# A change to a kernel

A Trainium2 kernel in raw Bass. Each change is traced through the code before it is run; then its result is given, and at the end why.

## The inputs

From the reference program:

~~~python
kernel_name = 'mk_xattn_ffn_d1_seqx_r8_d83af4'
~~~

The reference program's inputs, by name, type and shape:

~~~text
x: float32 [64, 64, 256]
ctx_2048: float32 [64, 64, 256]
mask_BxS2_ik0: int32 [64, 64]
L0_xattn_Wq: float32 [256, 256]
L0_xattn_bq: float32 [256]
L0_xattn_Wk: float32 [256, 256]
L0_xattn_bk: float32 [256]
L0_xattn_Wv: float32 [256, 256]
L0_xattn_bv: float32 [256]
L0_xattn_Wo: float32 [256, 256]
L0_xattn_bo: float32 [256]
L0_xattn_ln_gamma: float32 [256]
L0_xattn_ln_beta: float32 [256]
L0_xattn_residual_scale: float32 []
L0_ffn_norm_w: float32 [256]
L0_ffn_w_gv: float32 [2048, 256]
L0_ffn_w_out: float32 [256, 1024]
~~~

## The kernel

This version passes the check below. Parts that the changes do not touch are left out, as marked.

~~~python
from contextlib import ExitStack
import numpy as np
import concourse.bass as bass
from concourse import mybir
ALU = mybir.AluOpType
ACT = mybir.ActivationFunctionType
AX = mybir.AxisListType
F32 = mybir.dt.float32
BF16 = mybir.dt.bfloat16
F32R = mybir.dt.float32r
I32 = mybir.dt.int32
I16 = mybir.dt.int16
P = 128
BATCH, SEQ, D = 64, 64, 256
HEADS, HD = 16, 16
HIDDEN = 1024
TOKENS = BATCH * SEQ
GROUP = 512
GROUPS = TOKENS // GROUP
TILES = GROUP // P
KC = D // P
HC = HIDDEN // P
HPC = HEADS // KC
VS = HD + 1
EPS = 1e-5
QB = 127.0
SCORE_CLIP = 50.0
EXP_HIGH = float(np.exp(np.float64(SCORE_CLIP)))
EXP_LOW = float(np.exp(np.float64(-SCORE_CLIP)))
PROBS_EPS = 1e-8
ROUND = 1.5 * 2.0 ** 23
SCORE_BANK = (0, 1, 2)
WEIGH_BANK = (1, 2, 0, 1)
X_BANK, AV_BANK, Q_BANK, O_BANK, K_BANK, V_BANK = (2, 0), (2, 0), (1, 1), (2, 0), (2, 0), (1, 2)
def nth(step, per_step, i):
    return step * per_step + i + 1
def build_program(nc, x, ctxT, maskT, wqT, wkT, wvT, woT, bqc, bkc, bvc, bo, gamma, beta, rscale,
                  norm_w, wgvT, woutT, ident, out):
    stack = ExitStack()
    with stack:
        def sb(name, shape, dtype=F32):
            return stack.enter_context(nc.sbuf_tensor(name, shape, dtype))
        def sem(name):
            return stack.enter_context(nc.semaphore(name))
# ... lines 45 to 47 left out
        w_out8 = sb("w_out8", [P, HC, D], BF16)
        wraw = sb("wraw", [P, KC, 2 * HIDDEN])
        wraw2 = sb("wraw2", [P, HC, D])
        eye = sb("eye", [P, P])
        eye16 = sb("eye16", [P, P], BF16)
# ... lines 53 to 115 left out
        h_floor = sb("h_floor", [P, TILES])
        res_t = sb("res_t", [P, TILES, D])
        z8 = sb("z8", [P, TILES, D], I16)
        z8T = sb("z8T", [P, KC, GROUP], BF16)
        sg = sb("sg", [P, 2, GROUP])
        h_t = wraw[:, 0, :].rearrange("p (b a n) -> p b a n", b=2, a=2)
        hmax = sb("hmax", [P, 2])
        hm = sb("hm", [P, 2])
        hq = sb("hq", [P, 2])
        hd = sb("hd", [P, 2])
        h8 = sb("h8", [P, 2, HIDDEN], I16)
        h8T = sb("h8T", [P, HC, P], BF16)
        y_t = wraw2[:, TILES:2 * TILES, :]
        bank = [stack.enter_context(nc.psum_tensor(f"bank{i}", [P, GROUP], F32)) for i in range(3)]
        gv_ps = stack.enter_context(nc.psum_tensor("gv_ps", [P, 2, 2, GROUP], F32))
        ffn_ps = stack.enter_context(nc.psum_tensor("ffn_ps", [P, GROUP], F32))
        x_early = [[gv_ps[:, i, c, :] for c in range(KC)] for i in (0, 1)]
        q_early = [[gv_ps[:, i, c, :] for c in range(KC)] for i in (1, 0)]
        ffn16 = ffn_ps[:, :].bitcast(BF16)
        ffn_int = ffn_ps[:, :].bitcast(I16)
        loaded_proj, loaded_rest = sem("loaded_proj"), sem("loaded_rest")
        loaded_wffn = [sem(f"loaded_wffn{part}") for part in range(KC + 1)]
        x_loaded, ctx_loaded, xb_loaded = sem("x_loaded"), sem("ctx_loaded"), sem("xb_loaded")
        chain = sem("chain")
        wsum_ready, wtot_ready, wround_ready, wtern_ready = (sem(n) for n in ("wsum_ready", "wtot_ready", "wround_ready", "wtern_ready"))
        bvrep_ready, wobv_ready = sem("bvrep_ready"), sem("wobv_ready")
        pool_set, qbd_zeroed, vbd_set, eye16_ready = sem("pool_set"), sem("qbd_zeroed"), sem("vbd_set"), sem("eye16_ready")
# ... lines 143 to 157 left out
            sem(n) for n in ("stats3_done", "mv3_done", "sq3_done", "root3_done", "norm3_ready"))
        z_ready, zmax_ready, zscale_done, cg_ready, floor_done = (
            sem(n) for n in ("z_ready", "zmax_ready", "zscale_done", "cg_ready", "floor_done"))
        z8_ready, z8T_ready, z8T_copied = (sem(n) for n in ("z8_ready", "z8T_ready", "z8T_copied"))
        res_ready, gv_ready, silu_ready, h_ready = (sem(n) for n in ("res_ready", "gv_ready", "silu_ready", "h_ready"))
        hmax_ready, hscale_done, h8_ready = (sem(n) for n in ("hmax_ready", "hscale_done", "h8_ready"))
        h8T_ready, h8T_copied, y_ps_ready, y_ready = (sem(n) for n in ("h8T_ready", "h8T_copied", "y_ps_ready", "y_ready"))
        hd_ready, norm1_ready, res_scale_ready, bounds_ready, means_ready, table_ready = (
            sem(n) for n in ("hd_ready", "norm1_ready", "res_scale_ready", "bounds_ready", "means_ready", "table_ready"))
        stored = sem("stored")
        stood_dve, stood_pool = sem("stood_dve"), sem("stood_pool")
        x_v = x.rearrange("(g t p) d -> g p t d", t=TILES, p=P)
        out_v = out.rearrange("(g t p) d -> g p t d", t=TILES, p=P)
        ctx_v = ctxT.rearrange("(c p) (g n) -> p c g n", p=P, n=GROUP)
        N_PROJ, N_REST = 6, 8
        block = stack.enter_context(nc.Block())
        def steps(eng, first_step, step):
            first_step()
            with eng.Fori(1, GROUPS - 2) as k:
                step(k, True, True, True, True)
            step(GROUPS - 2, True, True, True, False)
            step(GROUPS - 1, True, True, False, False)
            step(GROUPS, False, True, False, False)
        def starts(k):
            return isinstance(k, int) and k == 0
        def low_part(queue, whole, parts, c, done):
            queue.tensor_tensor(parts[1][:, c, :], whole[:, c, :], parts[0][:, c, :].bitcast(F32), ALU.subtract).then_inc(done, 1)
        @block.sync
        def _(sp):
            def load_x(k):
                sp.dma_start(x_t[:, :, :], x_v[k]).then_inc(x_loaded, 16)
            def load_xb(k):
                sp.dma_start(xb[:, :, :], x_v[k]).then_inc(xb_loaded, 16)
            def load_ctx(k):
                for c in range(KC):
                    sp.dma_start(ctx_t[:, c, :], ctx_v[:, c, k, :]).then_inc(ctx_loaded, 16)
# ... lines 194 to 215 left out
            def spread_q(k, c):
                sp.wait_ge(q_copied, nth(k, KC, c))
                if c == 0 and starts(k):
                    sp.wait_ge(qbd_zeroed, 1)
                elif c == 0:
                    sp.wait_ge(scores_ready, nth(k - 1, 8, 7))
                for h in range(HPC):
                    sp.dma_start(q_bd[HD * h:HD * h + HD, c, h, :],
                                 qT[HD * h:HD * h + HD, c, :]).then_inc(q_spread[c], 16)
            def store(k, t):
                sp.wait_ge(y_ready, nth(k, TILES, t))
                sp.dma_start(out_v[k - 1][:, t, :], y_t[:, t, :]).then_inc(stored, 16)
            def step(k, attend, feed, ahead, far):
                if far:
                    sp.wait_ge(xh_ready, nth(k + 1, TILES, TILES - 1))
                    load_x(k + 2)
                if ahead:
                    sp.wait_ge(ctx_split, nth(k, KC, 1))
                    load_ctx(k + 1)
                if attend and not starts(k):
                    sp.wait_ge(x1_ready, nth(k - 1, TILES, TILES - 1))
                    load_xb(k)
                for t in range(TILES):
                    if ahead and t < KC:
                        spread_q(k + 1, t)
                    if feed:
                        store(k, t)
            for c in range(KC):
                spread_q(0, c)
            steps(sp, lambda: step(0, True, False, True, True), step)
            sp.wait_ge(stored, 16 * TILES * (GROUPS + 1))
        @block.gpsimd
        def _(pool):
            def stand():
                pool.sem_inc(stood_pool, 1)
# ... lines 251 to 269 left out
            def feed_scales(k):
                tt = nc.gpsimd.tensor_tensor
                pool.wait_ge(zscale_done, nth(k, 2, 0))
                tt(cg[:, :], zd[:, :], cs[:, :], ALU.mult).then_inc(cg_ready, 1)
                pool.wait_ge(cg_ready, nth(k, 1, 0))
                tt(cg_inv[:, :], cg[:, :], c_neg[:, :], ALU.pow).then_inc(floor_done, 1)
                tt(cgo[:, :], cg[:, :], c_out[:, :], ALU.mult).then_inc(floor_done, 1)
                pool.wait_ge(floor_done, nth(k, 3, 1))
                tt(h_floor[:, :], cg_inv[:, :], c_eps[:, :], ALU.mult).then_inc(floor_done, 1)
            def down_scale(k, t):
                c = slice(t % 2, t % 2 + 1)
                pool.wait_ge(hscale_done, nth(k, 2 * TILES, 2 * t))
                nc.gpsimd.tensor_tensor(hd[:, c], hm[:, c], cgo[:, t:t + 1], ALU.mult).then_inc(hd_ready, 1)
            def tops(k):
                if not starts(k):
                    pool.wait_ge(probs_ready, nth(k - 1, 3, 2))
                    pool.wait_ge(last_probs_ready, nth(k - 1, 2, 1))
                stand()
                nc.gpsimd.tensor_copy(top[:, :], top_all[:, bass.ds(k * TILES, TILES)]).then_inc(top_ready, 1)
# ... lines 289 to 295 left out
            def split_ctx(k):
                pool.wait_ge(ctx_high, nth(k, KC, 1))
                for c in range(KC):
                    low_part(nc.gpsimd, ctx_t, ctx_2, c, ctx_split)
# ... lines 300 to 303 left out
            def residual(k):
                pool.wait_ge(xb_loaded, 16 * (k + 1))
                stand()
                for t in range(TILES):
                    ins = nc.gpsimd.tensor_tensor(xb[:, t, :], xb[:, t, :], beta_b[:, :], ALU.add)
                ins.then_inc(xb_ready, 1)
# ... lines 310 to 342 left out
            def step(k, attend, feed, ahead, far):
                if attend:
                    tops(k)
                if feed:
                    feed_norm(k)
                    feed_scales(k)
                if attend:
                    clip_last(k)
                if ahead:
                    split_ctx(k + 1)
                if far:
                    ahead_norm(k + 2)
                if feed:
                    down_scale(k, 0)
                if ahead:
                    split_x(k + 1)
                if feed:
                    down_scale(k, 1)
                if attend:
                    residual(k)
                if feed:
                    down_scale(k, 2)
                    down_scale(k, 3)
                if attend:
                    out_norm(k)
# ... lines 368 to 375 left out
            steps(pool, first_step, step)
        @block.tensor
        def _(pe):
            for done, n in ((z8T_ready, 1), (gv_ready, 16), (h8T_ready, TILES), (y_ps_ready, TILES)):
                pe.sem_inc(done, n)
            def output_bias():
                pe.wait_ge(bvrep_ready, 1)
                for c in range(KC):
                    mm = nc.tensor.matmul(ffn_ps[:, 0:D], bv_rep[:, c, :], w_o[:, c, :], start=c == 0, stop=c == KC - 1)
                mm.then_inc(wobv_ready, 1)
            def weight_sums():
                pe.wait_ge(wsum_ready, KC + 1)
# ... lines 388 to 390 left out
            def x_turn(k, c, where=None):
                if where is None:
                    where = bank[X_BANK[c]]
                    pe.wait_ge(exp_done, nth(k - 1, 8, 5 + c))
                for t in range(TILES):
                    if c == 0:
                        pe.wait_ge(xh_ready, nth(k, TILES, t))
                    mm = nc.tensor.transpose(where[:, t * P:(t + 1) * P], xh[:, t, c * P:(c + 1) * P], eye[:, :])
                mm.then_inc(xT_ready, 1)
# ... lines 400 to 406 left out
            def project(c, w, src, where, done, split=None):
                three_passes(where[:, :], lambda a, i: w[a][:, i, c * P:(c + 1) * P], lambda b, i: src[b][:, i, :], split).then_inc(done, 1)
            def q_project(k, c, where=None):
                if starts(k):
                    pe.wait_ge(x_high, KC)
                else:
                    pe.wait_ge(x_split, nth(k, KC, 1))
                if where is None:
                    where = bank[Q_BANK[c]]
                    if c == 0:
                        pe.wait_ge(av_ready, nth(k - 1, TILES, 3))
                    else:
                        pe.wait_ge(q_copied, nth(k, KC, 0))
                project(c, w_q2, xhT_2, where, q_ready, x_split if starts(k) else None)
            def k_project(k, c):
                if c == 0:
                    pe.wait_ge(ctx_split, nth(k, KC, 1))
                if not starts(k):
                    pe.wait_ge(d_ready, nth(k - 1, TILES, 2 * c + 1))
                project(c, w_k2, ctx_2, bank[K_BANK[c]], k_ready)
            def v_project(k, half):
                if half == 1:
                    pe.wait_ge(k_copied, nth(k, KC, 0))
                else:
                    pe.wait_ge(q_copied, nth(k, KC, 1))
                    if not starts(k):
                        pe.wait_ge(av_ready, nth(k - 1, TILES, 3))
                for j in range(2):
                    t = 2 * half + j
                    mm = three_passes(bank[V_BANK[half]][:, j * D:(j + 1) * D],
                                      lambda a, i: ctx_2[a][:, i, t * P:(t + 1) * P], lambda b, i: w_v2[b][:, i, :])
                mm.then_inc(v_ready, 1)
            def scores(k, u):
                t, c = divmod(u, KC)
                if u == 0:
                    pe.wait_ge(k_copied, nth(k, KC, 1))
                if u < KC:
                    pe.wait_ge(q_spread[c], 16 * HPC * (k + 1))
                if u in (1, 2):
                    pe.wait_ge(v_copied, nth(k, 2, u - 1))
                if u >= 3:
                    pe.wait_ge(exp_done, nth(k, 8, u - 3))
                for e in range(2):
                    s = 2 * t + e
                    mm = nc.tensor.matmul(bank[SCORE_BANK[u % 3]][e * SEQ:(e + 1) * SEQ, :], kT[:, c, s * SEQ:(s + 1) * SEQ],
                                          q_bd[:, c, :, s * SEQ:(s + 1) * SEQ], start=True, stop=True)
                mm.then_inc(scores_ready, 1)
            def weigh(k, t, ahead):
                if t < 3:
                    pe.wait_ge(probs_ready, nth(k, 3, t))
                else:
                    pe.wait_ge(last_probs_ready, nth(k, 2, 1))
                if t == 0:
                    pe.wait_ge(exp_done, nth(k, 8, 7))
                elif t < 3 and ahead:
                    pe.wait_ge(xT_copied, nth(k + 1, KC, t - 1))
                elif t == 3:
                    pe.wait_ge(av_ready, nth(k, TILES, 0))
                if t == 0:
                    pe.wait_ge(v_copied, nth(k, 2, 1))
                where = bank[WEIGH_BANK[t]][:, 0:2 * HPC * VS].rearrange("p (e h j) -> p e h j", e=2, h=HPC)
                for h in range(HPC):
                    for c in range(KC):
                        for half in range(2):
                            row = c * SEQ + half * 32
                            mm = nc.tensor.matmul(where[row:row + 32, :, h, :],
                                                  probs[:, c * HPC + h, t, half * 32:half * 32 + 32],
                                                  v_bd[:, t, c * HPC + h, :], start=True, stop=True, tile_position=(0, row))
                mm.then_inc(weighed, 1)
            def av_turn(k, half):
                pe.wait_ge(av_ready, nth(k, TILES, 2 * half + 1))
                for j in range(2):
                    t = 2 * half + j
                    for e in range(2):
                        where = bank[AV_BANK[half]][:, j * D:(j + 1) * D].rearrange("p (c e s) -> p e c s", c=KC, e=2)
                        mm = nc.tensor.transpose(where[:, e], av[:, t, e * HPC:(e + 1) * HPC, :].rearrange("p h d -> p (h d)"), eye[:, :])
                mm.then_inc(avT_ready, 1)
            def o_project(k, half):
                pe.wait_ge(avT_copied, nth(k, 2, half))
                for j in range(2):
                    t = 2 * half + j
                    for c in range(KC):
                        mm = nc.tensor.matmul(bank[O_BANK[half]][:, j * D:(j + 1) * D], avT[:, t, c, :], w_o[:, c, :],
                                              start=c == 0, stop=c == KC - 1)
                mm.then_inc(o_ready, 1)
            def z_turn(k):
                if isinstance(k, int) and k == 1 or not isinstance(k, int):
                    pe.wait_ge(wtern_ready, 3)
                    pe.wait_ge(eye16_ready, 1)
                pe.wait_ge(y_ready, nth(k - 1, TILES, TILES - 1))
                pe.wait_ge(z8_ready, nth(k, TILES, TILES - 1))
                for c in range(KC):
                    for t in range(TILES):
                        mm = nc.tensor.transpose(ffn16[:, c * GROUP + t * P:c * GROUP + (t + 1) * P],
                                                 z8[:, t, c * P:(c + 1) * P].bitcast(BF16), eye16[:, :])
                mm.then_inc(z8T_ready, 1)
            def gate_value(k, t):
                for half in range(2):
                    if t == 0 and half == 0:
                        pe.wait_ge(z8T_copied, nth(k, 1, 0))
                    n = 2 * t + half - 2
                    pe.wait_ge(h_ready, nth(k, 8, n) if n >= 0 else nth(k - 1, 8, 8 + n))
                    for part in (1, 0):
                        at = part * HIDDEN + half * GROUP
                        for i in range(KC):
                            mm = nc.tensor.matmul(gv_ps[:, half, part, :], z8T[:, i, t * P:(t + 1) * P],
                                                  w_gv8[:, i, at:at + GROUP], start=i == 0, stop=i == KC - 1)
                        mm.then_inc(gv_ready, 1)
            def h_turn(k, t):
                pe.wait_ge(h8_ready, nth(k, TILES, t))
                if t > 0:
                    pe.wait_ge(y_ready, nth(k, TILES, t - 1))
                for i in range(HC):
                    mm = nc.tensor.transpose(ffn16[:, i * P:(i + 1) * P], h8[:, t % 2, i * P:(i + 1) * P].bitcast(BF16), eye16[:, :])
                mm.then_inc(h8T_ready, 1)
            def down(k, t):
                pe.wait_ge(h8T_copied, nth(k, TILES, t))
                for i in range(HC):
                    mm = nc.tensor.matmul(ffn_ps[:, 0:D], h8T[:, i, :], w_out8[:, i, :], start=i == 0, stop=i == HC - 1)
                mm.then_inc(y_ps_ready, 1)
            def step(k, attend, feed, ahead, far):
                if attend:
                    for u in range(8):
                        scores(k, u)
                if feed:
                    z_turn(k)
                if ahead:
                    x_turn(k + 1, 0)
                    x_turn(k + 1, 1)
                if feed:
                    gate_value(k, 0)
                if attend:
                    weigh(k, 0, ahead)
                    weigh(k, 1, ahead)
                    weigh(k, 2, ahead)
                if feed:
                    gate_value(k, 1)
                if attend:
                    weigh(k, 3, ahead)
                    av_turn(k, 0)
                if feed:
                    h_turn(k, 0)
                    gate_value(k, 2)
                    down(k, 0)
                if attend:
                    av_turn(k, 1)
                if ahead:
                    q_project(k + 1, 0)
                if feed:
                    h_turn(k, 1)
                    gate_value(k, 3)
                    down(k, 1)
                if ahead:
                    q_project(k + 1, 1)
                if attend:
                    o_project(k, 0)
                if feed:
                    h_turn(k, 2)
                if attend:
                    o_project(k, 1)
                if feed:
                    down(k, 2)
                if ahead:
                    k_project(k + 1, 0)
                    k_project(k + 1, 1)
                if feed:
                    h_turn(k, 3)
                if ahead:
                    v_project(k + 1, 0)
                if feed:
                    down(k, 3)
                if ahead:
                    v_project(k + 1, 1)
# ... lines 580 to 610 left out
        def _(act):
            act.sem_inc(silu_ready, 8)
            act.sem_inc(h8_ready, TILES)
            act.sem_inc(z8T_copied, 1)
            act.sem_inc(h8T_copied, TILES)
            act.sem_inc(res_ready, TILES)
            def load_table(func):
                nc.scalar.activation(warm[:, :], ones[:, 0:1], func).then_inc(table_ready, 1)
            def x_norm(k, tiles):
                if tiles[0] == 0:
                    act.wait_ge(norm1_ready, nth(k, 1, 0))
                    if not starts(k):
                        act.wait_ge(xT_ready, nth(k - 1, KC, 1))
                for t in tiles:
                    nc.scalar.activation(xh[:, t, :], x_t[:, t, :], ACT.Identity, scale=rstd1[:, t:t + 1],
                                         bias=neg_m_rstd1[:, t:t + 1]).then_inc(xh_ready, 1)
# ... lines 627 to 643 left out
            def q_evac(k, c, where=None):
                act.wait_ge(q_ready, nth(k, KC, c))
                if not starts(k):
                    act.wait_ge(q_spread[c], 16 * HPC * k)
                nc.scalar.activation(qT[:, c, :], (bank[Q_BANK[c]] if where is None else where)[:, :], ACT.Identity, bias=bq_c[:, c:c + 1]).then_inc(q_copied, 1)
            def k_evac(k, c):
                act.wait_ge(k_ready, nth(k, KC, c))
                if c == 0 and not starts(k):
                    act.wait_ge(scores_ready, nth(k - 1, 8, 7))
                nc.scalar.activation(kT[:, c, :], bank[K_BANK[c]][:, :], ACT.Identity, bias=bk_c[:, c:c + 1]).then_inc(k_copied, 1)
# ... lines 654 to 664 left out
            def exps(k, u):
                t, c = divmod(u, KC)
                act.wait_ge(scores_ready, nth(k, 8, u))
                if c == 0 and not starts(k):
                    act.wait_ge(weighed, nth(k - 1, TILES, t))
                nc.scalar.activation(probs[:, c * HPC:(c + 1) * HPC, t, :],
                                     bank[SCORE_BANK[u % 3]][:, :].rearrange("p (h s) -> p h s", s=SEQ),
                                     ACT.Exp, scale=HD ** -0.5).then_inc(exp_done, 1)
            def z_evac(k):
                act.wait_ge(z8T_ready, nth(k, 1, 0))
                act.wait_ge(gv_ready, nth(k - 1, 16, 15))
                nc.scalar.activation(z8T[:, :, :].rearrange("p c n -> p (c n)"), ffn_int, ACT.Copy).then_inc(z8T_copied, 1)
            def weight_ints(part):
                act.wait_ge(wround_ready, part + 1)
                raw, to = ((wraw2[:, :, :], w_out8[:, :, :]), (wraw[:, 0, :], w_gv8[:, 0, :]), (wraw[:, 1, :], w_gv8[:, 1, :]))[part]
                nc.scalar.activation(to, raw, ACT.Copy, bias=-ROUND).then_inc(wtern_ready, 1)
            def residual(k, t):
                if t == 0:
                    act.wait_ge(res_scale_ready, nth(k - 1, 3, 2))
                    act.wait_ge(y_ready, nth(k - 1, TILES, TILES - 1))
                nc.scalar.activation(res_t[:, t, :], x1[:, t, :], ACT.Identity, scale=one_r1[:, t:t + 1],
                                     bias=neg_m_r1[:, t:t + 1]).then_inc(res_ready, 1)
            def silu(k, t):
                for half in range(2):
                    n = 2 * t + half
                    act.wait_ge(gv_ready, nth(k, 16, 2 * n))
                    if n == 0:
                        act.wait_ge(cg_ready, nth(k, 1, 0))
                    act.wait_ge(h_ready, nth(k, 8, n - 2) if n >= 2 else nth(k - 1, 8, 6 + n))
                    nc.scalar.activation(sg[:, half, :], gv_ps[:, half, 1, :], ACT.Silu, scale=cg[:, t:t + 1]).then_inc(silu_ready, 1)
            def h_quant(k, t):
                act.wait_ge(hscale_done, nth(k, 2 * TILES, 2 * t + 1))
                act.wait_ge(h8T_ready, nth(k, TILES, t - 2) if t >= 2 else nth(k - 1, TILES, 2 + t))
                nc.scalar.activation(h8[:, t % 2, :], h_t[:, t % 2, :, :].rearrange("p a b -> p (a b)"), ACT.Copy,
                                     scale=hq[:, t % 2:t % 2 + 1]).then_inc(h8_ready, 1)
            def h_evac(k, t):
                act.wait_ge(h8T_ready, nth(k, TILES, t))
                nc.scalar.activation(h8T[:, :, :].rearrange("p c n -> p (c n)"), ffn_int, ACT.Copy).then_inc(h8T_copied, 1)
            def av_evac(k, half):
                act.wait_ge(avT_ready, nth(k, 2, half))
                if half == 0 and not starts(k):
                    act.wait_ge(o_ready, nth(k - 1, 2, 1))
                nc.scalar.activation(avT[:, 2 * half:2 * half + 2, :, :].rearrange("p t c n -> p (t c n)"),
                                     bank[AV_BANK[half]][:, :], ACT.Copy).then_inc(avT_copied, 1)
            def step(k, attend, feed, ahead, far):
                if attend:
                    for u in range(8):
                        exps(k, u)
                if feed:
                    z_evac(k)
                    load_table(ACT.Silu)
                    silu(k, 0)
                if ahead:
                    x_evac(k + 1, 0)
                    x_evac(k + 1, 1)
                    ctx_highs(k + 1)
                    x_highs(k + 1)
                if feed:
                    h_quant(k, 0)
                    silu(k, 1)
                    residual(k, 0)
                if attend:
                    av_evac(k, 0)
                if feed:
                    h_evac(k, 0)
                    h_quant(k, 1)
                    silu(k, 2)
                    residual(k, 1)
                if attend:
                    av_evac(k, 1)
                if feed:
                    h_evac(k, 1)
                if ahead:
                    q_evac(k + 1, 0)
                if feed:
                    h_quant(k, 2)
                    silu(k, 3)
                if ahead:
                    q_evac(k + 1, 1)
                if ahead and feed:
                    load_table(ACT.Exp)
                if feed:
                    h_evac(k, 2)
                if feed:
                    h_quant(k, 3)
                    residual(k, 2)
                    residual(k, 3)
                if ahead:
                    k_evac(k + 1, 0)
                if far:
                    x_norm(k + 2, (0, 1))
                if ahead:
                    k_evac(k + 1, 1)
                if feed:
                    h_evac(k, 3)
                if far:
                    x_norm(k + 2, (2, 3))
                if ahead:
                    v_evac(k + 1, 0)
                    v_evac(k + 1, 1)
# ... lines 765 to 799 left out
        def _(dve):
# ... lines 801 to 806 left out
            def stand():
                dve.sem_inc(stood_dve, 1)
# ... lines 809 to 813 left out
            def ahead_stats(k):
                dve.wait_ge(x_loaded, 16 * (k + 1))
                for t in range(TILES):
                    nc.vector.bn_stats(stat1[:, t, :], x_t[:, t, :]).then_inc(stats1_done, 1)
                aggregate(k, stat1, mv1, stats1_done, mv1_done)
# ... lines 819 to 834 left out
            def clip(k, pairs):
                dve.wait_ge(top_ready, nth(k, 1, 0))
                for t in pairs:
                    dve.wait_ge(exp_done, nth(k, 8, 2 * t + 1))
                    p = probs[:, :, t, :]
                    nc.vector.tensor_scalar(p, p, top[:, t:t + 1], EXP_LOW, ALU.min, ALU.max).then_inc(
                        probs_ready if t < 3 else last_probs_ready, 1 if t < 3 else KC)
            def normalise(k, t):
                w = bank[WEIGH_BANK[t]][:, 0:HPC * 2 * VS].rearrange("p (g j) -> p g j", j=VS)
                dve.wait_ge(weighed, nth(k, TILES, t))
                nc.vector.reciprocal(zr[:, t, :], w[:, :, HD]).then_inc(zr_ready, 1)
                dve.wait_ge(zr_ready, nth(k, TILES, t))
                if t == 0 and not starts(k):
                    dve.wait_ge(avT_ready, nth(k - 1, 2, 1))
                nc.vector.scalar_tensor_tensor(
                    out=av[:, t, :, :], in0=w[:, :, 0:HD], scalar=1.0 / (1.0 + PROBS_EPS),
                    in1=zr[:, t, :].unsqueeze(2).broadcast_to([P, 2 * HPC, HD]),
                    op0=ALU.mult, op1=ALU.mult).then_inc(av_ready, 1)
            def attend_out(k):
                for t in range(TILES):
                    dve.wait_ge(o_ready, nth(k, 2, t // 2))
                    nc.vector.tensor_tensor(d_t[:, t, :], bank[O_BANK[t // 2]][:, (t % 2) * D:(t % 2 + 1) * D],
                                            bo_b[:, :], ALU.add).then_inc(d_ready, 1)
            def attend_stats(k):
                for t in range(TILES):
                    dve.wait_ge(d_ready, nth(k, TILES, t))
                    nc.vector.bn_stats(stat2[:, t, :], d_t[:, t, :]).then_inc(stats2_done, 1)
            def attend_centre(k):
                aggregate(k, stat2, mv2, stats2_done, mv2_done)
                dve.wait_ge(mv2_done, nth(k, TILES, TILES - 1))
                for t in range(TILES):
                    nc.vector.scalar_tensor_tensor(out=dg[:, t, :], in0=d_t[:, t, :], scalar=mv2[:, t, 0:1],
                                                   in1=gamma_b[:, :], op0=ALU.subtract, op1=ALU.mult).then_inc(dg_ready, 1)
# ... lines 868 to 886 left out
            def feed_quant(k):
                if not (isinstance(k, int) and k > 1):
                    dve.wait_ge(wtern_ready, 3)
                dve.wait_ge(norm3_ready, nth(k, 1, 0))
                dve.wait_ge(zmax_ready, nth(k - 1, 1, 0))
                nc.vector.scalar_tensor_tensor(out=zd[:, :], in0=zmax[:, :], scalar=1.0 / QB, in1=z_floor[:, :],
                                               op0=ALU.mult, op1=ALU.max).then_inc(zscale_done, 1)
                dve.wait_ge(zscale_done, nth(k, 2, 0))
                nc.vector.reciprocal(zq[:, :], zd[:, :]).then_inc(zscale_done, 1)
                dve.wait_ge(zscale_done, nth(k, 2, 1))
                dve.wait_ge(z8T_ready, nth(k - 1, 1, 0))
                for t in range(TILES):
                    nc.vector.tensor_scalar(z8[:, t, :], z_t[:, t, :], zq[:, t:t + 1], None, ALU.mult).then_inc(z8_ready, 1)
            def hidden(k, t):
                b = t % 2
                for half in range(2):
                    n = 2 * t + half
                    dve.wait_ge(silu_ready, nth(k, 8, n))
                    dve.wait_ge(gv_ready, nth(k, 16, 2 * n + 1))
                    if half == 0:
                        dve.wait_ge(h8_ready, nth(k, TILES, t - 2) if t >= 2 else nth(k - 1, TILES, 2 + t))
                    nc.vector.tensor_tensor(h_t[:, b, half, :], gv_ps[:, half, 0, :], sg[:, half, :], ALU.mult).then_inc(h_ready, 1)
                dve.wait_ge(h_ready, nth(k, 8, 2 * t + 1))
                nc.vector.tensor_reduce(hmax[:, b:b + 1], h_t[:, b, :, :], AX.XY, ALU.max, apply_absolute_value=True).then_inc(hmax_ready, 1)
                dve.wait_ge(hmax_ready, nth(k, TILES, t))
                if t == 0:
                    dve.wait_ge(floor_done, nth(k, 3, 2))
                c = slice(b, b + 1)
                nc.vector.tensor_scalar(hm[:, c], hmax[:, c], h_floor[:, t:t + 1], 1.0 / QB, ALU.max, ALU.mult).then_inc(hscale_done, 1)
                dve.wait_ge(hscale_done, nth(k, 2 * TILES, 2 * t))
                nc.vector.reciprocal(hq[:, c], hm[:, c]).then_inc(hscale_done, 1)
            def feed_out(k, t):
                dve.wait_ge(y_ps_ready, nth(k, TILES, t))
                dve.wait_ge(hd_ready, nth(k, TILES, t))
                dve.wait_ge(res_ready, nth(k, TILES, t))
                if t == 0:
                    dve.wait_ge(stored, 16 * TILES * k)
                nc.vector.scalar_tensor_tensor(out=y_t[:, t, :], in0=ffn_ps[:, 0:D], scalar=hd[:, t % 2:t % 2 + 1],
                                               in1=res_t[:, t, :], op0=ALU.mult, op1=ALU.add).then_inc(y_ready, 1)
            def step(k, attend, feed, ahead, far):
                if feed:
                    feed_quant(k)
                if attend:
                    clip(k, range(3))
                if far:
                    ahead_stats(k + 2)
                if feed:
                    hidden(k, 0)
                if attend:
                    normalise(k, 0)
                    normalise(k, 1)
                    normalise(k, 2)
                if feed:
                    hidden(k, 1)
                if attend:
                    normalise(k, 3)
                if feed:
                    feed_out(k, 0)
                    hidden(k, 2)
                if feed:
                    feed_out(k, 1)
                    hidden(k, 3)
                if attend:
                    attend_out(k)
                    attend_stats(k)
                if feed:
                    feed_out(k, 2)
                if attend:
                    attend_centre(k)
                    attend_residual(k)
                    feed_scale(k)
                if feed:
                    feed_out(k, 3)
            for done, n in ((h_ready, 8), (hmax_ready, TILES), (hscale_done, 2 * TILES),
                            (zscale_done, 2), (z8_ready, TILES), (y_ready, TILES)):
                dve.sem_inc(done, n)
            ahead_stats(0)
            dve.wait_ge(loaded_proj, 16 * N_PROJ)
# ... lines 965 to 1013 left out
def kernel(x, ctx_2048, mask_BxS2_ik0, L0_xattn_Wq, L0_xattn_bq, L0_xattn_Wk, L0_xattn_bk, L0_xattn_Wv,
# ... lines 1015 to 1018 left out
    def arr(a):
        return np.ascontiguousarray(np.asarray(a))
    def chunks(v):
        return arr(np.asarray(v).reshape(KC, P).T)
# ... lines 1023 to 1036 left out
    args = [nc.dram_tensor(n, a.shape, mybir.dt.from_np(a.dtype), kind="ExternalInput").ap() for n, a in arrays.items()]
    out = nc.dram_tensor("y_out", (TOKENS, D), F32, kind="ExternalOutput").ap()
# ... lines 1039 to 1042 left out
~~~

## The check

Each version is built for the chip and then run in the instruction-level simulator with its race detector on. The run must end, and the outputs must be finite and agree with the reference within bounds. A version can fail by a data race, a semaphore race, a deadlock, NaN or inf, wrong values, a read of memory that it has not written, or a refusal by the build. The simulator fills memory that was never written with NaN and refuses most reads of bytes that still belong to an earlier tile. The race detector takes semaphore waits and drains, with what follows from them, as order. Queue order serves between TensorE's matmuls and transposes, except in the row-tile case below; on another engine it does not order a compute instruction's write after an earlier compute instruction's read, whatever the distance. It also counts as data races, when nothing orders them, two engines on one PSUM bank and 32-partition quadrant, reads included; two matmuls from different row tiles of one tiling mode into one bank and quadrant; and two Pool instructions in which different Q7 cores both read or both write the same 16 partitions, the cores being counted from each operand's start partition. A wait on an engine's compute instruction covers its earlier compute instructions. Most reads of SBUF or PSUM bytes last written under another tensor's name are refused, padding included.

## Change 1, to the kernel above

~~~diff
--- before.py
+++ after.py
@@ -116,23 +116,23 @@
         h_floor = sb("h_floor", [P, TILES])
         res_t = sb("res_t", [P, TILES, D])
         z8 = sb("z8", [P, TILES, D], I16)
-        z8T = sb("z8T", [P, KC, GROUP], BF16)
+        z8Ti = sb("z8Ti", [P, TILES * KC, P], I16)
+        z8T = sb("z8T", [P, TILES * KC, P], BF16)
         sg = sb("sg", [P, 2, GROUP])
         h_t = wraw[:, 0, :].rearrange("p (b a n) -> p b a n", b=2, a=2)
         hmax = sb("hmax", [P, 2])
-        hm = sb("hm", [P, 2])
-        hq = sb("hq", [P, 2])
-        hd = sb("hd", [P, 2])
-        h8 = sb("h8", [P, 2, HIDDEN], I16)
-        h8T = sb("h8T", [P, HC, P], BF16)
+        hm = sb("hm", [P, TILES])
+        hq = sb("hq", [P, TILES])
+        hd = sb("hd", [P, TILES])
+        h8 = wraw[:, 1, 0:HIDDEN].bitcast(I16).rearrange("p (b n) -> p b n", b=2)
+        h8Ti = wraw[:, 1, HIDDEN:2 * HIDDEN].bitcast(I16).rearrange("p (b i n) -> p b i n", b=2, i=HC)
+        h8T = sb("h8T", [P, 2, HC, P], BF16)
         y_t = wraw2[:, TILES:2 * TILES, :]
         bank = [stack.enter_context(nc.psum_tensor(f"bank{i}", [P, GROUP], F32)) for i in range(3)]
         gv_ps = stack.enter_context(nc.psum_tensor("gv_ps", [P, 2, 2, GROUP], F32))
         ffn_ps = stack.enter_context(nc.psum_tensor("ffn_ps", [P, GROUP], F32))
         x_early = [[gv_ps[:, i, c, :] for c in range(KC)] for i in (0, 1)]
         q_early = [[gv_ps[:, i, c, :] for c in range(KC)] for i in (1, 0)]
-        ffn16 = ffn_ps[:, :].bitcast(BF16)
-        ffn_int = ffn_ps[:, :].bitcast(I16)
         loaded_proj, loaded_rest = sem("loaded_proj"), sem("loaded_rest")
         loaded_wffn = [sem(f"loaded_wffn{part}") for part in range(KC + 1)]
         x_loaded, ctx_loaded, xb_loaded = sem("x_loaded"), sem("ctx_loaded"), sem("xb_loaded")
@@ -158,14 +158,15 @@
             sem(n) for n in ("stats3_done", "mv3_done", "sq3_done", "root3_done", "norm3_ready"))
         z_ready, zmax_ready, zscale_done, cg_ready, floor_done = (
             sem(n) for n in ("z_ready", "zmax_ready", "zscale_done", "cg_ready", "floor_done"))
-        z8_ready, z8T_ready, z8T_copied = (sem(n) for n in ("z8_ready", "z8T_ready", "z8T_copied"))
+        z8_ready, z8T_landed, z8T_copied = (sem(n) for n in ("z8_ready", "z8T_landed", "z8T_copied"))
         res_ready, gv_ready, silu_ready, h_ready = (sem(n) for n in ("res_ready", "gv_ready", "silu_ready", "h_ready"))
         hmax_ready, hscale_done, h8_ready = (sem(n) for n in ("hmax_ready", "hscale_done", "h8_ready"))
-        h8T_ready, h8T_copied, y_ps_ready, y_ready = (sem(n) for n in ("h8T_ready", "h8T_copied", "y_ps_ready", "y_ready"))
+        h8T_landed = [sem(f"h8T_landed{b}") for b in range(2)]
+        h8T_copied, y_ps_ready, y_ready = (sem(n) for n in ("h8T_copied", "y_ps_ready", "y_ready"))
         hd_ready, norm1_ready, res_scale_ready, bounds_ready, means_ready, table_ready = (
             sem(n) for n in ("hd_ready", "norm1_ready", "res_scale_ready", "bounds_ready", "means_ready", "table_ready"))
         stored = sem("stored")
-        stood_dve, stood_pool = sem("stood_dve"), sem("stood_pool")
+        stood_dve, stood_pool, stood_sp = sem("stood_dve"), sem("stood_pool"), sem("stood_sp")
         x_v = x.rearrange("(g t p) d -> g p t d", t=TILES, p=P)
         out_v = out.rearrange("(g t p) d -> g p t d", t=TILES, p=P)
         ctx_v = ctxT.rearrange("(c p) (g n) -> p c g n", p=P, n=GROUP)
@@ -225,7 +226,19 @@
             def store(k, t):
                 sp.wait_ge(y_ready, nth(k, TILES, t))
                 sp.dma_start(out_v[k - 1][:, t, :], y_t[:, t, :]).then_inc(stored, 16)
+            def turn_z(k):
+                sp.wait_ge(z8_ready, nth(k, TILES, TILES - 1))
+                sp.wait_ge(z8T_copied, nth(k - 1, 1, 0))
+                sp.sem_inc(stood_sp, 1)
+                sp.dma_start_transpose(z8Ti[:, :, :], z8[:, :, :].rearrange("p t d -> p (t d)")).then_inc(z8T_landed, 16)
+            def turn_h(k, t):
+                sp.wait_ge(h8_ready, nth(k, TILES, t))
+                sp.wait_ge(h8T_copied, nth(k, TILES, t - 2) if t >= 2 else nth(k - 1, TILES, 2 + t))
+                sp.sem_inc(stood_sp, 1)
+                sp.dma_start_transpose(h8Ti[:, t % 2, :, :], h8[:, t % 2, :]).then_inc(h8T_landed[t % 2], 16)
             def step(k, attend, feed, ahead, far):
+                if feed:
+                    turn_z(k)
                 if far:
                     sp.wait_ge(xh_ready, nth(k + 1, TILES, TILES - 1))
                     load_x(k + 2)
@@ -235,11 +248,21 @@
                 if attend and not starts(k):
                     sp.wait_ge(x1_ready, nth(k - 1, TILES, TILES - 1))
                     load_xb(k)
-                for t in range(TILES):
-                    if ahead and t < KC:
-                        spread_q(k + 1, t)
-                    if feed:
-                        store(k, t)
+                if feed:
+                    turn_h(k, 0)
+                    turn_h(k, 1)
+                    store(k, 0)
+                    turn_h(k, 2)
+                if ahead:
+                    spread_q(k + 1, 0)
+                if feed:
+                    store(k, 1)
+                    turn_h(k, 3)
+                if ahead:
+                    spread_q(k + 1, 1)
+                if feed:
+                    store(k, 2)
+                    store(k, 3)
             for c in range(KC):
                 spread_q(0, c)
             steps(sp, lambda: step(0, True, False, True, True), step)
@@ -277,7 +300,7 @@
                 pool.wait_ge(floor_done, nth(k, 3, 1))
                 tt(h_floor[:, :], cg_inv[:, :], c_eps[:, :], ALU.mult).then_inc(floor_done, 1)
             def down_scale(k, t):
-                c = slice(t % 2, t % 2 + 1)
+                c = slice(t, t + 1)
                 pool.wait_ge(hscale_done, nth(k, 2 * TILES, 2 * t))
                 nc.gpsimd.tensor_tensor(hd[:, c], hm[:, c], cgo[:, t:t + 1], ALU.mult).then_inc(hd_ready, 1)
             def tops(k):
@@ -376,7 +399,7 @@
             steps(pool, first_step, step)
         @block.tensor
         def _(pe):
-            for done, n in ((z8T_ready, 1), (gv_ready, 16), (h8T_ready, TILES), (y_ps_ready, TILES)):
+            for done, n in ((gv_ready, 16), (y_ps_ready, TILES)):
                 pe.sem_inc(done, n)
             def output_bias():
                 pe.wait_ge(bvrep_ready, 1)
@@ -489,47 +512,30 @@
                         mm = nc.tensor.matmul(bank[O_BANK[half]][:, j * D:(j + 1) * D], avT[:, t, c, :], w_o[:, c, :],
                                               start=c == 0, stop=c == KC - 1)
                 mm.then_inc(o_ready, 1)
-            def z_turn(k):
-                if isinstance(k, int) and k == 1 or not isinstance(k, int):
-                    pe.wait_ge(wtern_ready, 3)
-                    pe.wait_ge(eye16_ready, 1)
-                pe.wait_ge(y_ready, nth(k - 1, TILES, TILES - 1))
-                pe.wait_ge(z8_ready, nth(k, TILES, TILES - 1))
-                for c in range(KC):
-                    for t in range(TILES):
-                        mm = nc.tensor.transpose(ffn16[:, c * GROUP + t * P:c * GROUP + (t + 1) * P],
-                                                 z8[:, t, c * P:(c + 1) * P].bitcast(BF16), eye16[:, :])
-                mm.then_inc(z8T_ready, 1)
             def gate_value(k, t):
                 for half in range(2):
                     if t == 0 and half == 0:
+                        if isinstance(k, int) and k == 1 or not isinstance(k, int):
+                            pe.wait_ge(wtern_ready, 3)
                         pe.wait_ge(z8T_copied, nth(k, 1, 0))
                     n = 2 * t + half - 2
                     pe.wait_ge(h_ready, nth(k, 8, n) if n >= 0 else nth(k - 1, 8, 8 + n))
                     for part in (1, 0):
                         at = part * HIDDEN + half * GROUP
                         for i in range(KC):
-                            mm = nc.tensor.matmul(gv_ps[:, half, part, :], z8T[:, i, t * P:(t + 1) * P],
+                            mm = nc.tensor.matmul(gv_ps[:, half, part, :], z8T[:, t * KC + i, :],
                                                   w_gv8[:, i, at:at + GROUP], start=i == 0, stop=i == KC - 1)
                         mm.then_inc(gv_ready, 1)
-            def h_turn(k, t):
-                pe.wait_ge(h8_ready, nth(k, TILES, t))
-                if t > 0:
-                    pe.wait_ge(y_ready, nth(k, TILES, t - 1))
-                for i in range(HC):
-                    mm = nc.tensor.transpose(ffn16[:, i * P:(i + 1) * P], h8[:, t % 2, i * P:(i + 1) * P].bitcast(BF16), eye16[:, :])
-                mm.then_inc(h8T_ready, 1)
             def down(k, t):
                 pe.wait_ge(h8T_copied, nth(k, TILES, t))
+                pe.wait_ge(y_ready, nth(k, TILES, t - 1) if t else nth(k - 1, TILES, TILES - 1))
                 for i in range(HC):
-                    mm = nc.tensor.matmul(ffn_ps[:, 0:D], h8T[:, i, :], w_out8[:, i, :], start=i == 0, stop=i == HC - 1)
+                    mm = nc.tensor.matmul(ffn_ps[:, 0:D], h8T[:, t % 2, i, :], w_out8[:, i, :], start=i == 0, stop=i == HC - 1)
                 mm.then_inc(y_ps_ready, 1)
             def step(k, attend, feed, ahead, far):
                 if attend:
                     for u in range(8):
                         scores(k, u)
-                if feed:
-                    z_turn(k)
                 if ahead:
                     x_turn(k + 1, 0)
                     x_turn(k + 1, 1)
@@ -545,7 +551,6 @@
                     weigh(k, 3, ahead)
                     av_turn(k, 0)
                 if feed:
-                    h_turn(k, 0)
                     gate_value(k, 2)
                     down(k, 0)
                 if attend:
@@ -553,15 +558,12 @@
                 if ahead:
                     q_project(k + 1, 0)
                 if feed:
-                    h_turn(k, 1)
                     gate_value(k, 3)
                     down(k, 1)
                 if ahead:
                     q_project(k + 1, 1)
                 if attend:
                     o_project(k, 0)
-                if feed:
-                    h_turn(k, 2)
                 if attend:
                     o_project(k, 1)
                 if feed:
@@ -569,8 +571,6 @@
                 if ahead:
                     k_project(k + 1, 0)
                     k_project(k + 1, 1)
-                if feed:
-                    h_turn(k, 3)
                 if ahead:
                     v_project(k + 1, 0)
                 if feed:
@@ -611,8 +611,6 @@
         def _(act):
             act.sem_inc(silu_ready, 8)
             act.sem_inc(h8_ready, TILES)
-            act.sem_inc(z8T_copied, 1)
-            act.sem_inc(h8T_copied, TILES)
             act.sem_inc(res_ready, TILES)
             def load_table(func):
                 nc.scalar.activation(warm[:, :], ones[:, 0:1], func).then_inc(table_ready, 1)
@@ -670,10 +668,6 @@
                 nc.scalar.activation(probs[:, c * HPC:(c + 1) * HPC, t, :],
                                      bank[SCORE_BANK[u % 3]][:, :].rearrange("p (h s) -> p h s", s=SEQ),
                                      ACT.Exp, scale=HD ** -0.5).then_inc(exp_done, 1)
-            def z_evac(k):
-                act.wait_ge(z8T_ready, nth(k, 1, 0))
-                act.wait_ge(gv_ready, nth(k - 1, 16, 15))
-                nc.scalar.activation(z8T[:, :, :].rearrange("p c n -> p (c n)"), ffn_int, ACT.Copy).then_inc(z8T_copied, 1)
             def weight_ints(part):
                 act.wait_ge(wround_ready, part + 1)
                 raw, to = ((wraw2[:, :, :], w_out8[:, :, :]), (wraw[:, 0, :], w_gv8[:, 0, :]), (wraw[:, 1, :], w_gv8[:, 1, :]))[part]
@@ -694,12 +688,12 @@
                     nc.scalar.activation(sg[:, half, :], gv_ps[:, half, 1, :], ACT.Silu, scale=cg[:, t:t + 1]).then_inc(silu_ready, 1)
             def h_quant(k, t):
                 act.wait_ge(hscale_done, nth(k, 2 * TILES, 2 * t + 1))
-                act.wait_ge(h8T_ready, nth(k, TILES, t - 2) if t >= 2 else nth(k - 1, TILES, 2 + t))
+                if t >= 2:
+                    act.wait_ge(h8T_copied, nth(k, TILES, t - 2))
+                else:
+                    act.wait_ge(h8T_copied, nth(k - 1, TILES, 2 + t))
                 nc.scalar.activation(h8[:, t % 2, :], h_t[:, t % 2, :, :].rearrange("p a b -> p (a b)"), ACT.Copy,
-                                     scale=hq[:, t % 2:t % 2 + 1]).then_inc(h8_ready, 1)
-            def h_evac(k, t):
-                act.wait_ge(h8T_ready, nth(k, TILES, t))
-                nc.scalar.activation(h8T[:, :, :].rearrange("p c n -> p (c n)"), ffn_int, ACT.Copy).then_inc(h8T_copied, 1)
+                                     scale=hq[:, t:t + 1]).then_inc(h8_ready, 1)
             def av_evac(k, half):
                 act.wait_ge(avT_ready, nth(k, 2, half))
                 if half == 0 and not starts(k):
@@ -711,7 +705,6 @@
                     for u in range(8):
                         exps(k, u)
                 if feed:
-                    z_evac(k)
                     load_table(ACT.Silu)
                     silu(k, 0)
                 if ahead:
@@ -725,15 +718,11 @@
                     residual(k, 0)
                 if attend:
                     av_evac(k, 0)
-                if feed:
-                    h_evac(k, 0)
                     h_quant(k, 1)
                     silu(k, 2)
                     residual(k, 1)
                 if attend:
                     av_evac(k, 1)
-                if feed:
-                    h_evac(k, 1)
                 if ahead:
                     q_evac(k + 1, 0)
                 if feed:
@@ -744,8 +733,6 @@
                 if ahead and feed:
                     load_table(ACT.Exp)
                 if feed:
-                    h_evac(k, 2)
-                if feed:
                     h_quant(k, 3)
                     residual(k, 2)
                     residual(k, 3)
@@ -755,8 +742,6 @@
                     x_norm(k + 2, (0, 1))
                 if ahead:
                     k_evac(k + 1, 1)
-                if feed:
-                    h_evac(k, 3)
                 if far:
                     x_norm(k + 2, (2, 3))
                 if ahead:
@@ -894,9 +879,17 @@
                 dve.wait_ge(zscale_done, nth(k, 2, 0))
                 nc.vector.reciprocal(zq[:, :], zd[:, :]).then_inc(zscale_done, 1)
                 dve.wait_ge(zscale_done, nth(k, 2, 1))
-                dve.wait_ge(z8T_ready, nth(k - 1, 1, 0))
                 for t in range(TILES):
                     nc.vector.tensor_scalar(z8[:, t, :], z_t[:, t, :], zq[:, t:t + 1], None, ALU.mult).then_inc(z8_ready, 1)
+            def z_copy(k):
+                dve.wait_ge(z8T_landed, 16 * k)
+                if not (isinstance(k, int) and k == 1):
+                    dve.wait_ge(gv_ready, nth(k - 1, 16, 15))
+                nc.vector.tensor_copy(z8T[:, :, :], z8Ti[:, :, :]).then_inc(z8T_copied, 1)
+            def h_copy(k, t):
+                dve.wait_ge(h8T_landed[t % 2], 32 * (k - 1) + 16 * (t // 2 + 1))
+                dve.wait_ge(y_ps_ready, nth(k, TILES, t - 2) if t >= 2 else nth(k - 1, TILES, 2 + t))
+                nc.vector.tensor_copy(h8T[:, t % 2, :, :], h8Ti[:, t % 2, :, :]).then_inc(h8T_copied, 1)
             def hidden(k, t):
                 b = t % 2
                 for half in range(2):
@@ -911,8 +904,8 @@
                 dve.wait_ge(hmax_ready, nth(k, TILES, t))
                 if t == 0:
                     dve.wait_ge(floor_done, nth(k, 3, 2))
-                c = slice(b, b + 1)
-                nc.vector.tensor_scalar(hm[:, c], hmax[:, c], h_floor[:, t:t + 1], 1.0 / QB, ALU.max, ALU.mult).then_inc(hscale_done, 1)
+                c = slice(t, t + 1)
+                nc.vector.tensor_scalar(hm[:, c], hmax[:, b:b + 1], h_floor[:, t:t + 1], 1.0 / QB, ALU.max, ALU.mult).then_inc(hscale_done, 1)
                 dve.wait_ge(hscale_done, nth(k, 2 * TILES, 2 * t))
                 nc.vector.reciprocal(hq[:, c], hm[:, c]).then_inc(hscale_done, 1)
             def feed_out(k, t):
@@ -921,13 +914,15 @@
                 dve.wait_ge(res_ready, nth(k, TILES, t))
                 if t == 0:
                     dve.wait_ge(stored, 16 * TILES * k)
-                nc.vector.scalar_tensor_tensor(out=y_t[:, t, :], in0=ffn_ps[:, 0:D], scalar=hd[:, t % 2:t % 2 + 1],
+                nc.vector.scalar_tensor_tensor(out=y_t[:, t, :], in0=ffn_ps[:, 0:D], scalar=hd[:, t:t + 1],
                                                in1=res_t[:, t, :], op0=ALU.mult, op1=ALU.add).then_inc(y_ready, 1)
             def step(k, attend, feed, ahead, far):
                 if feed:
                     feed_quant(k)
                 if attend:
                     clip(k, range(3))
+                if feed:
+                    z_copy(k)
                 if far:
                     ahead_stats(k + 2)
                 if feed:
@@ -938,18 +933,21 @@
                     normalise(k, 2)
                 if feed:
                     hidden(k, 1)
+                    h_copy(k, 0)
                 if attend:
                     normalise(k, 3)
                 if feed:
+                    hidden(k, 2)
+                    h_copy(k, 1)
                     feed_out(k, 0)
-                    hidden(k, 2)
-                if feed:
+                    hidden(k, 3)
+                    h_copy(k, 2)
                     feed_out(k, 1)
-                    hidden(k, 3)
                 if attend:
                     attend_out(k)
                     attend_stats(k)
                 if feed:
+                    h_copy(k, 3)
                     feed_out(k, 2)
                 if attend:
                     attend_centre(k)
@@ -958,7 +956,7 @@
                 if feed:
                     feed_out(k, 3)
             for done, n in ((h_ready, 8), (hmax_ready, TILES), (hscale_done, 2 * TILES),
-                            (zscale_done, 2), (z8_ready, TILES), (y_ready, TILES)):
+                            (zscale_done, 2), (z8_ready, TILES), (z8T_copied, 1), (h8T_copied, TILES), (y_ready, TILES)):
                 dve.sem_inc(done, n)
             ahead_stats(0)
             dve.wait_ge(loaded_proj, 16 * N_PROJ)
~~~

### Trace

1. Hunks in order.
- Buffers: `z8Ti` (I16) is new and `z8T` becomes [P, 8, P]. `hm`, `hq`, `hd` widen to TILES columns. `h8` and `h8Ti` become views of `wraw[:, 1, :]`. `h8T` gets two slots. `ffn16` and `ffn_int` go.
- Semaphores: `z8T_landed`, `h8T_landed[2]` and `stood_sp` replace `z8T_ready` and `h8T_ready`.
- SP: `turn_z` and `turn_h` are DMA transposes; the `step` order of stores and spreads changes.
- Pool: `down_scale` indexes by t.
- PE: `z_turn` and `h_turn` go, `gate_value` takes the `wtern_ready` wait, `down` gets a `y_ready` wait, presets shrink.
- ACT: `z_evac`, `h_evac` and two presets go; `h_quant` waits `h8T_copied`; lines leave `step`.
- DVE: `z_copy` and `h_copy` are added, indices become t, `step` is reordered, two presets are added.

2. Buffer growth. `z8Ti` adds 8*128*2 = 2048 bytes per partition and `h8T` adds 2048. `h8` leaves its own 2*1024*2 = 4096 bytes. The small columns add 3*2*4 = 24 bytes. The net is about +24 bytes, so space is no concern.

3. View shapes. `wraw[:, 1, 0:1024]` as I16 is 2048 elements, that is b=2 by n=1024. The upper half is 2048 elements, that is b=2, i=8, n=128. Both fit `wraw`'s second chunk. `h_t` is `wraw[:, 0, :]`, disjoint from them.

4. Transposes. `turn_z` takes [128, 1024] in 2-byte elements from SP, with an SBUF destination. The Trainium skill's DMA page requires an HWDGE issuer, a 2-byte dtype and a partition count that is a multiple of 16; all hold. Block t*KC+i of `z8Ti` is the 128 columns at t*256+i*128, which matches `z8T[:, t * KC + i, :]`. All transposes shown are issued from SP, so there is one transposing stream among the printed lines.

5. Semaphore values on SP and DVE. `z8T_copied` is preset to 1; `turn_z(1)` waits for nth(0,1,0) = 1, and `z_copy(1)` waits for `z8T_landed` 16. `h_copy(1,0)` waits `h8T_landed[0]` 16, t=2 waits 32, and group 2 starts at 48. `h8T_copied` is preset to 4, so `turn_h(1,0)` waits nth(0,4,2) = 3 and t=2 waits nth(1,4,0) = 5. These agree with two landings per parity and group.

6. PSUM. `down(k, t)` writes `ffn_ps` after `y_ready` of the preceding tile: for k=1, t=0 it waits nth(0,4,3) = 4, the preset. The removed `h_turn` wait is thereby replaced. `h_copy(k, t)` waits `y_ps_ready` of t-2 before overwriting slot t%2, so `h8T` is held until its matmuls finish.

7. Removed waits. `z_turn`'s `wtern_ready` moved into `gate_value`; `feed_quant` waits for it too, before any `z8` of group 1, so a transpose into `wraw` comes after `weight_ints`. The `z8T_ready` wait in `feed_quant` went: does rewriting `z8` race with the earlier transpose's read? `z_copy(k - 1)` waits `z8T_landed` on DVE earlier, which closes it.

8. ACT `step`, the place where lines were dropped. After the change it reads:
`if attend:` / `av_evac(k, 0)` / `h_quant(k, 1)` / `silu(k, 2)` / `residual(k, 1)`.
The removed `if feed:` headed not only `h_evac(k, 0)` but also these three calls. They now run under `attend`. Which trips differ? In trips 1 to GROUPS - 1 = 7 both flags are true. In step 0 attend is true and feed is false; in step 8 attend is false and feed is true.

9. Does ACT run `step` with k=0? ACT's `first_step` is left out. Every call inside `steps` has feed=True, so the `if feed:` tests, and the `feed` in `if ahead and feed: load_table(ACT.Exp)`, have a purpose only for a call with feed=False. SP's own first step is `step(0, True, False, True, True)`. The printed lines point firmly at the same call on ACT.

10. Step 0 by hand, after `av_evac(0, 0)`. `h_quant(0, 1)` waits `hscale_done` nth(0,8,3) = 4, and DVE presets 8. It then waits `h8T_copied` nth(-1,4,3) = 0. Neither blocks. It reads `scale=hq[:, 1:2]`. The only writer of `hq` is `nc.vector.reciprocal(hq[:, c], hm[:, c])` in `hidden`, called only under feed, first at k=1. `hq` is its own tensor, so nothing has written those bytes.

11. The next calls. `silu(0, 2)`: `gv_ready` 9 is met by the preset 16, `h_ready` 3 by the preset 8, and n is not 0, so `cg_ready` is not awaited. It reads `cg[:, 2:3]`, whose only printed writer is `feed_scales`, under feed. `residual(0, 1)` skips its t==0 waits and reads `x1[:, 1, :]`. The attention output leading to `x1` of group 0 needs `o_ready`, which needs `av_evac(0, 1)`, queued on ACT after this call. So no group-0 result can be there yet, on any schedule.

12. Does a race come earlier? `h_quant(0, 1)` also reads `wraw[:, 0, 1024:2048]` and overwrites `wraw[:, 1, 512:1024]`, the raw weights. Whether that is unordered with the load DMA or rounding depends on where `weight_ints` sits in the unseen first step. If it ran before, its `wround_ready` waits order the writes after the load and the rounding, but not after its own read of `wraw[:, 1, :]` on ACT; if later, there is a race there and the weights of `w_gv8` are spoiled. So a race at this instruction is likely.

13. Later consequences. The stray `h8_ready` makes 5 in step 0, and `turn_h(1, 0)` waits for exactly nth(1,4,0) = 5. SP may therefore transpose `h8[:, 0, :]` before `h_quant(1, 0)`: an unordered DMA read and ACT write. `silu_ready` is likewise two ahead, so `hidden(1, 0)` can read `sg` early. In step 8 the three calls are missing, though the step-0 extras keep the totals equal; the hang one might expect from missing increments is not obvious.

14. Ranking. The unwritten `hq` read in step 0 is met first and follows on every schedule given that ACT enters `step` at k=0; the `cg` and `x1` reads follow directly. The possible `wraw` race at the same instruction is second, the certain `h8` race in group 1 comes later, and NaN spreading from `hq` is the third way the same fault may be named. The forecast is failure by a read of never-written memory.

Verdict before the run: it reads memory that it has not written, or goes out of bounds (chance of passing: 3 in 100).

### Result

The version deadlocked.

~~~text
DeadlockException: Deadlock detected!
simulate(): machine quiescent with 23 timeline(s) still parked — deadlock:
  core 0 I-2092: parked on SemWait { wait: SyncWait { sync_type: semaphore, id: 175, ant_name: Some("h_ready"), wait_mode: sem_ge_imm, wait_value: Some(69), wait_reg: None }, receive_overhead_ns: 29 }
  core 0 I-2637: parked on SemWait { wait: SyncWait { sync_type: semaphore, id: 177, ant_name: Some("hscale_done"), wait_mode: sem_ge_imm, wait_value: Some(70), wait_reg: None }, receive_overhead_ns: 4 }
  core 0 I-344: parked on SemWait { wait: SyncWait { sync_type: semaphore, id: 178, ant_name: Some("h8_ready"), wait_mode: sem_ge_imm, wait_value: Some(34), wait_reg: None }, receive_overhead_ns: 0 }
  core 0 I-3530: parked on SemWait { wait: SyncWait { sync_type: semaphore, id: 174, ant_name: Some("silu_ready"), wait_mode: sem_ge_imm, wait_value: Some(69), wait_reg: None }, receive_overhead_ns: 11 }
[cut]
~~~

## Trying a fix

Step 8 found it: `h_quant(k, 1)`, `silu(k, 2)` and `residual(k, 1)` lost their `if feed:`. At k=8, `h8_ready` stops at 33 below 34 and `silu_ready` at 68 below 69; `hidden(8, 2)` never supplies `h_ready` 69 or `hscale_done` 70. The message is cut.

~~~diff
--- before.py
+++ after.py
@@ -719,4 +719,5 @@
                 if attend:
                     av_evac(k, 0)
+                if feed:
                     h_quant(k, 1)
                     silu(k, 2)
~~~

The restored test issues the three calls in group 8, so `h8_ready` reaches 34, `silu_ready` reaches 69 and `hidden(8, 2)` can supply both others. Groups 1 to 7 keep their order and no space is added. The new last-group path has no cycle among the printed waits. A race in `wraw` or in the transposed buffers could still have been hidden, but their printed reuse waits cover both directions, so that risk weighs little. Chance of passing: 84 in 100.

The patched version passed the check.

The run confirms that one `if feed:` line ends the deadlock and that no race, unwritten read or wrong value was hidden behind it; the patched version was not run on a chip. The patch cures the fault: group 8 issues its three calls again. It adds no wait and gives up nothing of the change, and the DMA transposes stay. The printed code shows no second place to mend.

## Why change 1 failed

A wait is never met when skipped increments leave its semaphore below the count. The rule comes from the code: `wait_ge` passes only at its count, and the calls that supply the count are issued only where the flag above them is true. Before the change, the `if feed:` that headed `h_evac(k, 0)` protected the three calls. A chip would hang too; the Trainium skill's page on debugging hangs lists unsatisfiable semaphore waits as a cause (not run).

The trace in hindsight. Step 8 decides the case and holds. Step 9 then went wrong with "The printed lines point firmly at the same call on ACT": it inferred an ACT step at k = 0 from SP's lambda and otherwise redundant tests. The message refutes it. Two extra `silu_ready` increments would give 70, meeting 69, and one extra `h8_ready` would give 34.

Steps 10 and 11, the step-0 hazard of step 12 and the extras in step 13 fall with it. So do step 14's ranking, which leaves out a deadlock, and its forecast of a read of never-written memory. Step 13 dismissed the hang because "the step-0 extras keep the totals equal". The presets and the printed trips alone, with `step(GROUPS, False, True, False, False)` counted up to `h_quant(8, 2)`, where ACT stops, give `silu_ready` 68 against 69. The run reported none of the `hq`, `cg` and `x1` reads, the possible `wraw` race or the `h8` race, and the patched version passes with the calls under `feed` again.

To carry over. When a deletion takes an `if` line along with the call it headed, re-read which condition the following calls fall under, and count the semaphores in each trip where the two flags differ, the final one included. Mark as inferred any increment that would have to come from lines left out.
